# A change to a kernel

A Trainium2 kernel in Tile for eight cores. Each change is traced through the code before it is run; then its result is given, and at the end why.

## The inputs

From the reference program:

~~~python
kernel_name = 'mk_seq_preln_d1_jaxref_r8_f2696e'
_drawn_inputs = setup_float32
def setup_float32(seed: int=0):
    np.random.seed(seed)
    _w = jnp.asarray
    def _L0_attn_setup():
        import jax, jax.numpy as jnp
        import numpy as np
        NUM_HEADS = 16
        HIDDEN = 128
        HEAD = HIDDEN // NUM_HEADS
        key = jax.random.key(0)
        k1, k2 = jax.random.split(key)
        embeddings = jax.random.normal(k1, (4, 256, HIDDEN), dtype=jnp.float32)
        w_qkv = jax.random.normal(k2, (HIDDEN, 3 * HIDDEN), dtype=jnp.float32) * (1.0 / np.sqrt(HIDDEN))
        return {'embeddings': embeddings, 'w_qkv': w_qkv}
    _L0_attn_in = _L0_attn_setup()
    def _L0_ffn_setup():
        import jax, jax.numpy as jnp
        import numpy as np
        EPS = 1e-09
        key = jax.random.key(0)
        k1, k2, k3, k4 = jax.random.split(key, 4)
        B, T, H, D, E = (2, 256, 128, 128, 8)
        x = jax.random.normal(k1, (B, T, H), dtype=jnp.float32)
        gate_w = jax.random.normal(k2, (E, H), dtype=jnp.float32) * 0.02
        gate_up_proj = jax.random.normal(k3, (E, H, 2 * D), dtype=jnp.float32) * 0.02
        down_proj = jax.random.normal(k4, (E, D, H), dtype=jnp.float32) * 0.02
        return {'x': x, 'gate_w': gate_w, 'gate_up_proj': gate_up_proj, 'down_proj': down_proj}
    _L0_ffn_in = _L0_ffn_setup()
    _d = {'L0_attn_embeddings': _L0_attn_in['embeddings'], 'L0_attn_w_qkv': _L0_attn_in['w_qkv'], 'L0_ffn_gate_w': _L0_ffn_in['gate_w'], 'L0_ffn_gate_up_proj': _L0_ffn_in['gate_up_proj'], 'L0_ffn_down_proj': _L0_ffn_in['down_proj']}
    _x0 = _d['L0_attn_embeddings']
    _d['L0_attn_embeddings'] = jax.random.normal(jax.random.fold_in(jax.random.key(0), 1), (16, 512, 128), dtype=_x0.dtype)
    del _x0
    return _d
def setup_float32(seed=0):
    import zlib
    import numpy as np
    out = dict(_drawn_inputs(seed))
    spreads = {}
    factors = {'L0_ffn_gate_w': 8.0, 'L0_ffn_gate_up_proj': 8.0, 'L0_ffn_down_proj': 8.0}
    for name, (base, spread) in spreads.items():
        noise = np.random.default_rng([zlib.crc32(name.encode()), seed]).standard_normal(out[name].shape)
        drawn = base * np.exp(spread * noise) if base else spread * noise
        out[name] = jnp.asarray(drawn.astype(out[name].dtype))
    for name, factor in factors.items():
        out[name] = (out[name] * factor).astype(out[name].dtype)
    return out
def setup_inputs():
    return {k: jnp.asarray(v).astype(jnp.bfloat16) for k, v in setup_float32(0).items()}
~~~

## The kernel

This version passes the check below.

~~~python
import math
import concourse.bass as bass
from concourse import mybir
from concourse.masks import make_identity
F32 = mybir.dt.float32
BF16 = mybir.dt.bfloat16
ACT = mybir.ActivationFunctionType
ALU = mybir.AluOpType
AX = mybir.AxisListType
ENG = mybir.EngineType
NCORE = 8
H = 16
D = 8
HID = 128
NE = 8
SCALE = 1.0 / math.sqrt(128.0)
GROUPS = [list(range(8))]
BLOCKS = [(0, 0, 2), (0, 2, 2), (1, 0, 2), (1, 2, 2)]
def input_shard_spec():
    return {"L0_attn_embeddings": (("core_a", "core_b", "hbm"), None, None)}
def kernel(tc, ins, outs):
    nc = tc.nc
    x_d = ins["L0_attn_embeddings"]
    w_d = ins["L0_attn_w_qkv"]
    gw_d = ins["L0_ffn_gate_w"]
    gu_d = ins["L0_ffn_gate_up_proj"]
    dp_d = ins["L0_ffn_down_proj"]
    out_d = outs[0]
    PSUM = bass.MemoryType.PSUM
    DRAM = bass.MemoryType.DRAM
    with (
        tc.tile_pool(name="const", bufs=1) as cp,
        tc.tile_pool(name="work", bufs=2) as wp,
        tc.tile_pool(name="pt", bufs=5) as pp,
        tc.tile_pool(name="dr", bufs=2, space=DRAM) as drp,
        tc.tile_pool(name="ps_s", bufs=2, space=PSUM) as ps_s,
        tc.tile_pool(name="ps_f", bufs=2, space=PSUM) as ps_f,
        tc.tile_pool(name="ps_o", bufs=1, space=PSUM) as ps_o,
        tc.tile_pool(name="ps_m", bufs=1, space=PSUM) as ps_m,
    ):
        x_sb = cp.tile([128, 2, 4, HID], BF16, name="x_sb")
        xr = x_d.rearrange("b (p t) h -> p b t h", t=4)
        nc.sync.dma_start(out=x_sb[:, 0], in_=xr[:, 0])
        w_sb = cp.tile([128, 384], BF16, name="w_sb")
        nc.scalar.dma_start(out=w_sb[:], in_=w_d[:, :])
        nc.sync.dma_start(out=x_sb[:, 1], in_=xr[:, 1])
        gw_sb = cp.tile([NE, HID], BF16, name="gw_sb")
        nc.sync.dma_start(out=gw_sb[:], in_=gw_d[:, :])
        gu_sb = cp.tile([128, NE, 256], BF16, name="gu_sb")
        nc.sync.dma_start(out=gu_sb[:], in_=gu_d.rearrange("e h q -> h e q"))
        dp_sb = cp.tile([128, NE, HID], BF16, name="dp_sb")
        nc.sync.dma_start(out=dp_sb[:], in_=dp_d.rearrange("e q h -> q e h"))
        epsb = cp.tile([128, 1], F32, name="epsb")
        nc.vector.memset(epsb[:], 1e-5)
        idb = cp.tile([128, 128], BF16, name="idb")
        idf = cp.tile([128, 128], F32, name="idf")
        mask = cp.tile([128, H], F32, name="mask")
        nhalf = cp.tile([128, 8], F32, name="nhalf")
        vaug = cp.tile([128, 2, 4, H, 9], BF16, name="vaug")
        make_identity(nc, idb[:])
        nc.gpsimd.memset(mask[:], 1.0)
        nc.gpsimd.affine_select(
            out=mask[:], in_=mask[:], compare_op=ALU.is_ge, fill=0.0, base=0,
            pattern=[[-8, H]], channel_multiplier=1,
        )
        nc.gpsimd.affine_select(
            out=mask[:], in_=mask[:], compare_op=ALU.is_ge, fill=0.0, base=7,
            pattern=[[8, H]], channel_multiplier=-1,
        )
        nc.gpsimd.memset(nhalf[:], -0.5)
        nc.gpsimd.memset(vaug[:], 1.0)
        make_identity(nc, idf[:])
        kT = [cp.tile([128, 512], BF16, name=f"kT{b}") for b in range(2)]
        qT = [cp.tile([128, 512], BF16, name=f"qT{b}") for b in range(2)]
        qm = [[cp.tile([128, 512], BF16, name=f"qm{b}_{h}") for h in range(H)] for b in range(2)]
        xnT = [cp.tile([128, 512], BF16, name=f"xnT{b}") for b in range(2)]
        gwT = cp.tile([128, NE], F32, name="gwT")
        def ln_stats(src, nt):
            st = wp.tile([128, nt, 6], F32, name=f"st{nt}")
            mv = wp.tile([128, nt, 2], F32, name=f"mv{nt}")
            for t in range(nt):
                nc.vector.bn_stats(st[:, t, :], src[:, t, :])
            for t in range(nt):
                nc.vector.bn_aggr(mv[:, t, :], st[:, t, :])
            return mv
        def ln_rstd_pool(mv, nt):
            rs = wp.tile([128, nt], F32, name=f"rs{nt}")
            nc.gpsimd.tensor_scalar(rs[:], mv[:, :, 1], 1e-5, None, op0=ALU.add)
            nc.gpsimd.tensor_tensor(out=rs[:], in0=rs[:], in1=nhalf[:, :nt], op=ALU.pow)
            return rs
        def ln_rstd_act(mv, nt):
            rs = wp.tile([128, nt], F32, name=f"rs{nt}")
            nc.scalar.activation(rs[:], mv[:, :, 1], ACT.Sqrt, bias=epsb[:])
            nc.vector.reciprocal(rs[:], rs[:])
            return rs
        def ln_apply(xn, src, mv, rs, t):
            nc.vector.tensor_scalar(
                xn, src, mv[:, t, 0:1], rs[:, t : t + 1], op0=ALU.subtract, op1=ALU.mult
            )
        def stage_a(b):
            S = {}
            def stats():
                S["mv"] = ln_stats(x_sb[:, b], 4)
                S["rs"] = ln_rstd_act(S["mv"], 4) if b == 0 else ln_rstd_pool(S["mv"], 4)
                S["xn"] = wp.tile([128, 4, HID], BF16, name="xn")
            def trans():
                for t in range(4):
                    ln_apply(S["xn"][:, t, :], x_sb[:, b, t, :], S["mv"], S["rs"], t)
                tp = ps_m.tile([128, 512], BF16, name="tp", tag="m")
                for t in range(4):
                    nc.tensor.transpose(tp[:, t * 128 : (t + 1) * 128], S["xn"][:, t, :], idb[:])
                nc.vector.tensor_copy(xnT[b][:], tp[:])
            def qk():
                kp = ps_f.tile([128, 512], F32, name="kp", tag="f")
                nc.tensor.matmul(kp[:], w_sb[:, 128:256], xnT[b][:], start=True, stop=True)
                qp = ps_m.tile([128, 512], F32, name="qp", tag="m")
                nc.tensor.matmul(qp[:], w_sb[:, 0:128], xnT[b][:], start=True, stop=True)
                if b == 0:
                    nc.scalar.copy(kT[b][:], kp[:])
                else:
                    nc.vector.tensor_copy(kT[b][:], kp[:])
                nc.vector.tensor_copy(qT[b][:], qp[:])
            def v():
                vp = ps_f.tile([128, 4, H, D], F32, name="vp", tag="f")
                for t in range(4):
                    nc.tensor.matmul(
                        vp[:, t], xnT[b][:, t * 128 : (t + 1) * 128], w_sb[:, 256:384],
                        start=True, stop=True,
                    )
                nc.vector.tensor_copy(vaug[:, b, :, :, 0:8], vp[:])
            return stats, trans, qk, v
        def make_mask(b, h, eng):
            eng.tensor_scalar(
                qm[b][h][:], qT[b][:], mask[:, h : h + 1], 1.0, op0=ALU.mult, op1=ALU.mult
            )
        def attn_slot(blk, i, o_ps):
            b, t0, nt = BLOCKS[blk]
            q0, nq = t0 * 128, nt * 128
            nh = 2 // nt
            heads = [i * nh + j for j in range(nh)]
            s_ps = ps_s.tile([128, nh, 4, nq], F32, name=f"s_ps{nt}", tag="s")
            for j, h in enumerate(heads):
                for kc in range(4):
                    nc.tensor.matmul(
                        s_ps[:, j, kc], kT[b][:, kc * 128 : (kc + 1) * 128],
                        qm[b][h][:, q0 : q0 + nq], start=True, stop=True,
                    )
            p = pp.tile([128, nh, 4, nq], BF16, name=f"p{nt}", tag="p")
            nc.scalar.activation(p[:], s_ps[:], ACT.Exp, scale=SCALE)
            def pv():
                for j, h in enumerate(heads):
                    for qt in range(nt):
                        for kc in range(4):
                            nc.tensor.matmul(
                                o_ps[:, qt, h, :], p[:, j, kc, qt * 128 : (qt + 1) * 128],
                                vaug[:, b, kc, h, :],
                                start=(h == 0 and qt == 0 and kc == 0), stop=(kc == 3),
                                skip_group_check=True,
                            )
            return pv
        class Post:
            def __init__(self, blk, o_ps, last):
                self.b, self.t0, self.nt = BLOCKS[blk]
                self.o_ps, self.last = o_ps, last
                self.tok = self.nt * 128
                self.ne = 2 // self.nt
                self.gu, self.tbs = {}, {}
            def norm(self):
                nt, o_ps = self.nt, self.o_ps
                rec = wp.tile([128, nt, H], F32, name=f"rec{nt}")
                nc.vector.reciprocal(rec[:], o_ps[:, :, :, 8])
                ctx = wp.tile([128, nt, H, D], F32, name=f"ctx{nt}")
                nc.vector.tensor_tensor(
                    out=ctx[:], in0=o_ps[:, :, :, 0:8],
                    in1=rec[:].unsqueeze(3).to_broadcast([128, nt, H, D]), op=ALU.mult,
                )
                self.x1 = wp.tile([128, nt, HID], F32, name=f"x1{nt}", bufs=3)
                nc.vector.tensor_tensor(
                    out=self.x1[:], in0=ctx[:].rearrange("p t h d -> p t (h d)"),
                    in1=x_sb[:, self.b, self.t0 : self.t0 + nt, :], op=ALU.add,
                )
                self.mv = ln_stats(self.x1, nt)
                self.rs = ln_rstd_pool(self.mv, nt)
            def ln2(self):
                nt = self.nt
                h2 = wp.tile([128, nt, HID], F32, name=f"h2{nt}")
                for t in range(nt):
                    ln_apply(h2[:, t, :], self.x1[:, t, :], self.mv, self.rs, t)
                hp = ps_m.tile([128, nt * 128], F32, name=f"hp{nt}", tag="m")
                for t in range(nt):
                    nc.tensor.transpose(hp[:, t * 128 : (t + 1) * 128], h2[:, t, :], idf[:])
                self.h2T32 = wp.tile([128, nt * 128], F32, name=f"h2T32{nt}")
                nc.vector.tensor_copy(self.h2T32[:], hp[:])
                self.h2T = wp.tile([128, nt * 128], BF16, name=f"h2T{nt}")
                nc.vector.tensor_copy(self.h2T[:], self.h2T32[:])
            def logits(self):
                nt = self.nt
                bc = [128, nt, NE]
                lg = ps_m.tile([128, nt, NE], F32, name=f"lg{nt}", tag="m")
                for t in range(nt):
                    nc.tensor.matmul(
                        lg[:, t, :], self.h2T32[:, t * 128 : (t + 1) * 128], gwT[:],
                        start=True, stop=True,
                    )
                mx = wp.tile([128, nt], F32, name=f"mx{nt}")
                nc.vector.tensor_reduce(out=mx[:], in_=lg[:], op=ALU.max, axis=AX.X)
                self.sh = sh = wp.tile(bc, F32, name=f"sh{nt}")
                nc.vector.tensor_tensor(
                    out=sh[:], in0=lg[:], in1=mx[:].unsqueeze(2).to_broadcast(bc), op=ALU.subtract
                )
            def route(self):
                nt = self.nt
                bc = [128, nt, NE]
                pe = wp.tile(bc, F32, name=f"pe{nt}")
                nc.scalar.activation(pe[:], self.sh[:], ACT.Exp)
                sm = wp.tile([128, nt], F32, name=f"sm{nt}")
                nc.vector.tensor_reduce(out=sm[:], in_=pe[:], op=ALU.add, axis=AX.X)
                nc.vector.reciprocal(sm[:], sm[:])
                pn = wp.tile(bc, F32, name=f"pn{nt}")
                nc.vector.tensor_tensor(
                    out=pn[:], in0=pe[:], in1=sm[:].unsqueeze(2).to_broadcast(bc), op=ALU.mult
                )
                top = wp.tile([128, nt, 8], F32, name=f"top{nt}")
                for t in range(nt):
                    nc.vector.max(out=top[:, t, :], in_=pn[:, t, :])
                s2 = wp.tile([128, nt], F32, name=f"s2{nt}")
                nc.vector.scalar_tensor_tensor(
                    out=s2[:], in0=top[:, :, 0], scalar=1e-9, in1=top[:, :, 1],
                    op0=ALU.add, op1=ALU.add,
                )
                nc.vector.reciprocal(s2[:], s2[:])
                nc.vector.memset(top[:, :, 2:8], -1.0)
                rem = wp.tile(bc, F32, name=f"rem{nt}")
                for t in range(nt):
                    nc.vector.match_replace(
                        out=rem[:, t, :], in_to_replace=top[:, t, :],
                        in_values=pn[:, t, :], imm_value=0.0,
                    )
                sel = wp.tile(bc, F32, name=f"sel{nt}")
                nc.vector.tensor_tensor(out=sel[:], in0=pn[:], in1=rem[:], op=ALU.subtract)
                nc.vector.tensor_tensor(
                    out=sel[:], in0=sel[:], in1=s2[:].unsqueeze(2).to_broadcast(bc), op=ALU.mult
                )
                s3 = wp.tile([128, nt], F32, name=f"s3{nt}")
                nc.vector.tensor_reduce(out=s3[:], in_=sel[:], op=ALU.add, axis=AX.X)
                nc.vector.tensor_scalar(s3[:], s3[:], 1e-9, None, op0=ALU.add)
                nc.vector.reciprocal(s3[:], s3[:])
                self.r = wp.tile([128, NE, nt], BF16, name=f"r{nt}")
                nc.vector.scalar_tensor_tensor(
                    out=self.r[:].rearrange("p e t -> p t e"), in0=sel[:], scalar=0.5,
                    in1=s3[:].unsqueeze(2).to_broadcast(bc),
                    op0=ALU.mult, op1=ALU.mult,
                )
                self.c = wp.tile([128, NE, self.tok], BF16, name=f"c{nt}")
            def rbc_dma(self):
                nt = self.nt
                rt = ps_m.tile([NE * nt, 128], BF16, name=f"rt{nt}", tag="m")
                nc.tensor.transpose(rt[:], self.r[:].rearrange("p e t -> p (e t)"), idb[:])
                rts = wp.tile([NE * nt, 128], BF16, name=f"rts{nt}")
                nc.vector.tensor_copy(rts[:], rt[:])
                rd = drp.tile([NE * nt, 128], BF16, name=f"rd{nt}")
                nc.sync.dma_start(out=rd[:], in_=rts[:])
                self.rb = wp.tile([128, NE, self.tok], BF16, name=f"rb{nt}")
                nc.sync.dma_start(
                    out=self.rb[:].rearrange("p e q -> p (e q)"),
                    in_=rd[:].rearrange("a q -> (a q)").unsqueeze(0).to_broadcast([128, NE * self.tok]),
                )
            def rbc_pe(self):
                nt, n = self.nt, 2 * self.ne
                self.rb = []
                per = 4 // self.nt
                for i in range(NE // per):
                    rb = ps_s.tile([128, per, self.tok], F32, name=f"rbp{nt}", tag="s")
                    for e in range(per):
                        for t in range(nt):
                            nc.tensor.matmul(
                                rb[:, e, t * 128 : (t + 1) * 128],
                                self.r[:, i * per + e, t : t + 1].to_broadcast([128, 128]), idb[:],
                                start=True, stop=True,
                            )
                    self.rb += [rb[:, k * n : (k + 1) * n, :] for k in range(per // n)]
            def gu_mm(self, i, w, gu=None):
                ne, tok = self.ne, self.tok
                if w == 0:
                    if gu is None:
                        gu = ps_f.tile([128, 2, ne, tok], F32, name=f"gu{self.nt}", tag="f")[:]
                    self.gu[i] = gu
                for j in range(ne):
                    nc.tensor.matmul(
                        self.gu[i][:, w, j], gu_sb[:, i * ne + j, w * 128 : (w + 1) * 128],
                        self.h2T[:], start=True, stop=True,
                    )
            def glu(self, i):
                ne, tok, gu = self.ne, self.tok, self.gu[i]
                th = wp.tile([128, ne, tok], BF16, name="th", tag="th")
                nc.scalar.activation(th[:], gu[:, 0], ACT.Tanh, scale=0.5)
                ta = wp.tile([128, ne, tok], BF16, name="ta", tag="ta")
                nc.vector.scalar_tensor_tensor(
                    out=ta[:], in0=th[:], scalar=1.0, in1=gu[:, 0], op0=ALU.add, op1=ALU.mult
                )
                if i % 2 == 0:
                    self.tbs[i // 2] = wp.tile([128, 2, ne, tok], BF16, name="tb", tag="tb", bufs=6)
                nc.vector.tensor_tensor(
                    out=self.tbs[i // 2][:, i % 2], in0=ta[:], in1=gu[:, 1], op=ALU.mult
                )
            def group(self, i, gu=None):
                self.gu_mm(i, 0, gu)
                self.gu_mm(i, 1, gu)
                self.glu(i)
            def scale(self, i, eng):
                n = 2 * self.ne
                sl = slice(i * n, (i + 1) * n)
                rb = self.rb[i] if isinstance(self.rb, list) else self.rb[:, sl, :]
                eng.tensor_tensor(
                    out=self.c[:, sl, :], in0=self.tbs[i][:].rearrange("p a e q -> p (a e) q"),
                    in1=rb, op=ALU.mult,
                )
            def down(self):
                for t in range(self.nt):
                    self.down_mm(t)
                self.emit()
            def down_mm(self, t):
                nt = self.nt
                if t == 0:
                    self.dn = ps_m.tile([128, nt, HID], F32, name=f"dn{nt}", tag="m")
                dn = self.dn
                if True:
                    for e in range(NE):
                        nc.tensor.matmul(
                            dn[:, t, :], self.c[:, e, t * 128 : (t + 1) * 128], dp_sb[:, e, :],
                            start=(e == 0), stop=(e == NE - 1),
                        )
            def emit(self):
                nt, dn = self.nt, self.dn
                ob = wp.tile([128, nt * HID], BF16, name=f"ob{nt}")
                nc.vector.tensor_tensor(
                    out=ob[:], in0=self.x1[:].rearrange("p t h -> p (t h)"),
                    in1=dn[:].rearrange("p t h -> p (t h)"), op=ALU.add,
                )
                every = wp.tile([128, NCORE, nt * HID], BF16, name=f"every{nt}")
                with tc.collective(replica_groups=GROUPS, shared_outs=[every[:]], sems=1) as cc:
                    (recv,) = cc.sems
                    inc = cc.remote_dma_broadcast_einops(
                        every[:], ob[:], remote_sem=recv, repeat="R p f -> S p R f"
                    )
                    cc.wait_inc(recv, inc, acquire=[every[:]])
                ov = out_d.rearrange("(r b) (p t) h -> b p r t h", b=2, t=4)
                nc.sync.dma_start(
                    out=ov[self.b, :, :, self.t0 : self.t0 + nt, :],
                    in_=every[:].rearrange("p r (t h) -> p r t h", h=HID),
                )
        a0 = stage_a(0)
        a1 = stage_a(1)
        slots = [(blk, i) for blk in range(len(BLOCKS)) for i in range(8 * BLOCKS[blk][2])]
        pending = []
        sched = {}
        def at(s, f):
            sched.setdefault(s, []).append(f)
        with tc.manual_schedule(engines={ENG.PE, ENG.Activation}):
            for f in a0[:3]:
                f()
            for h in range(3):
                make_mask(0, h, nc.vector)
            for s, (blk, i) in enumerate(slots):
                nt = BLOCKS[blk][2]
                if i == 0:
                    o_ps = ps_o.tile([128, nt, H, 9], F32, name=f"o_ps{nt}", tag="o")
                pv = attn_slot(blk, i, o_ps)
                if s == 0:
                    a0[3]()
                if s < 13:
                    make_mask(0, s + 3, nc.vector)
                if s == 2:
                    gwp = ps_m.tile([128, NE], BF16, name="gwp", tag="m")
                    nc.tensor.transpose(gwp[:], gw_sb[:], idb[0:NE, 0:NE])
                    nc.vector.tensor_copy(gwT[:], gwp[:])
                if s in (3, 5, 7, 9):
                    a1[(s - 3) // 2]()
                if 12 <= s < 28:
                    make_mask(1, s - 12, nc.gpsimd)
                if len(pending) == 2:
                    pending.pop(0)()
                pending.append(pv)
                for f in sched.pop(s, []):
                    f()
                if i == 8 * nt - 1 and blk < len(BLOCKS) - 1:
                    P = Post(blk, o_ps, False)
                    at(s + 2, P.norm)
                    at(s + 6, P.ln2)
                    at(s + 8, P.logits)
                    at(s + 10, P.route)
                    at(s + 14, P.rbc_dma)
                    nu = 4 * nt
                    for g in range(nu):
                        k = s + 8 + (3 * g + 1) // 2
                        at(k, lambda P=P, g=g: P.gu_mm(g, 0))
                        at(k, lambda P=P, g=g: P.gu_mm(g, 1))
                        at(k + 1, lambda P=P, g=g: P.glu(g))
                    for g in range(nu // 2):
                        at(max(s + 20, s + 8 + 3 * g + 4), lambda P=P, g=g: P.scale(g, nc.gpsimd))
                    for t in range(nt):
                        at(s + 26 + t, lambda P=P, t=t: P.down_mm(t))
                    at(s + 26 + nt, P.emit)
            for pv in pending:
                pv()
            for s in sorted(sched):
                for f in sched[s]:
                    f()
            P = Post(len(BLOCKS) - 1, o_ps, True)
            P.norm()
            P.ln2()
            P.logits()
            for g in range(2 * P.nt):
                P.group(g)
            P.route()
            for g in range(2 * P.nt, 4 * P.nt):
                P.group(g)
            P.rbc_pe()
            for g in range(2 * P.nt):
                P.scale(g, nc.vector)
            P.down()
~~~

## The check

Each version is built for the chip and then run in the instruction-level simulator with its race detector on. The run must end, and the outputs must be finite and agree with the reference within bounds. A version can fail by a data race, a semaphore race, a deadlock, NaN or inf, wrong values, a read of memory that it has not written, or a refusal by the build. The simulator fills memory that was never written with NaN and refuses most reads of bytes that still belong to an earlier tile. Tile gives a tile its slot at its first write; tiles of one tag take their slots in the order in which the code first writes them, while other ready work may be reordered; a deadlock over slots is found when the kernel is built. The race detector takes semaphore waits and drains, with what follows from them, as order. Queue order serves between TensorE's matmuls and transposes, except in the row-tile case below; on another engine it does not order a compute instruction's write after an earlier compute instruction's read, whatever the distance. It also counts as data races, when nothing orders them, two engines on one PSUM bank and 32-partition quadrant, reads included; two matmuls from different row tiles of one tiling mode into one bank and quadrant; and two Pool instructions in which different Q7 cores both read or both write the same 16 partitions, the cores being counted from each operand's start partition. A wait on an engine's compute instruction covers its earlier compute instructions. Most reads of SBUF or PSUM bytes last written under another tensor's name are refused, padding included.

## Change 1, to the kernel above

~~~diff
--- before.py
+++ after.py
@@ -15,6 +15,7 @@
 NE = 8
 SCALE = 1.0 / math.sqrt(128.0)
 GROUPS = [list(range(8))]
+F2MAX = 40.0
 BLOCKS = [(0, 0, 2), (0, 2, 2), (1, 0, 2), (1, 2, 2)]
 def input_shard_spec():
     return {"L0_attn_embeddings": (("core_a", "core_b", "hbm"), None, None)}
@@ -50,31 +51,155 @@
         nc.sync.dma_start(out=gu_sb[:], in_=gu_d.rearrange("e h q -> h e q"))
         dp_sb = cp.tile([128, NE, HID], BF16, name="dp_sb")
         nc.sync.dma_start(out=dp_sb[:], in_=dp_d.rearrange("e q h -> q e h"))
+        warm = cp.tile([128, 512], BF16, name="warm")
         epsb = cp.tile([128, 1], F32, name="epsb")
-        nc.vector.memset(epsb[:], 1e-5)
+        thr = cp.tile([1, 1], F32, name="thr")
+        nhalf = cp.tile([128, 8], F32, name="nhalf")
+        vaug = cp.tile([128, 2, 4, H, 9], BF16, name="vaug")
+        vsafe = cp.tile([128, 2, 4, H, 9], BF16, name="vsafe")
         idb = cp.tile([128, 128], BF16, name="idb")
         idf = cp.tile([128, 128], F32, name="idf")
         mask = cp.tile([128, H], F32, name="mask")
-        nhalf = cp.tile([128, 8], F32, name="nhalf")
-        vaug = cp.tile([128, 2, 4, H, 9], BF16, name="vaug")
+        bd = cp.tile([128, H, D], F32, name="bd")
+        xres = cp.tile([128, 2, 4, HID], F32, name="xres")
+        nc.vector.memset(warm[:], 0.0)
+        nc.vector.memset(epsb[:], 1e-5)
+        nc.vector.memset(thr[:], -F2MAX)
+        nc.vector.memset(nhalf[:], -0.5)
+        nc.vector.memset(vaug[:, :, :, :, 8:9], 1.0)
+        def head_select(t, pat):
+            nc.gpsimd.memset(t, 1.0)
+            nc.gpsimd.affine_select(
+                out=t, in_=t, compare_op=ALU.is_ge, fill=0.0, base=0,
+                pattern=[[-8, H]] + pat, channel_multiplier=1,
+            )
+            nc.gpsimd.affine_select(
+                out=t, in_=t, compare_op=ALU.is_ge, fill=0.0, base=7,
+                pattern=[[8, H]] + pat, channel_multiplier=-1,
+            )
+        head_select(mask[:], [])
+        head_select(bd[:], [[0, D]])
         make_identity(nc, idb[:])
-        nc.gpsimd.memset(mask[:], 1.0)
-        nc.gpsimd.affine_select(
-            out=mask[:], in_=mask[:], compare_op=ALU.is_ge, fill=0.0, base=0,
-            pattern=[[-8, H]], channel_multiplier=1,
-        )
-        nc.gpsimd.affine_select(
-            out=mask[:], in_=mask[:], compare_op=ALU.is_ge, fill=0.0, base=7,
-            pattern=[[8, H]], channel_multiplier=-1,
-        )
-        nc.gpsimd.memset(nhalf[:], -0.5)
-        nc.gpsimd.memset(vaug[:], 1.0)
-        make_identity(nc, idf[:])
+        nc.gpsimd.tensor_copy(xres[:, 0], x_sb[:, 0])
+        nc.gpsimd.tensor_copy(xres[:, 1], x_sb[:, 1])
         kT = [cp.tile([128, 512], BF16, name=f"kT{b}") for b in range(2)]
         qT = [cp.tile([128, 512], BF16, name=f"qT{b}") for b in range(2)]
         qm = [[cp.tile([128, 512], BF16, name=f"qm{b}_{h}") for h in range(H)] for b in range(2)]
         xnT = [cp.tile([128, 512], BF16, name=f"xnT{b}") for b in range(2)]
         gwT = cp.tile([128, NE], F32, name="gwT")
+        def warm_pe(n):
+            for _ in range(n):
+                wps = ps_s.tile([128, 512], F32, name="wps", tag="s")
+                nc.tensor.matmul(wps[:], warm[:, 0:128], warm[:], start=True, stop=True)
+        def guard_gram():
+            gp = ps_f.tile([128, 2, 128], F32, name="gp", tag="f")
+            for i in range(2):
+                wi = w_sb[:, i * 128 : (i + 1) * 128]
+                nc.tensor.matmul(gp[:, i], wi, wi, start=True, stop=True)
+            g0 = wp.tile([128, 128], F32, name="g0")
+            nc.scalar.copy(g0[:], gp[:, 0])
+            return gp, g0
+        def guard_norms(gp, g0):
+            g1 = wp.tile([128, 128], F32, name="g1")
+            nc.vector.tensor_tensor(out=g1[:], in0=g0[:], in1=gp[:, 1], op=ALU.mult)
+            g2 = wp.tile([128, 128], F32, name="g2")
+            gr = wp.tile([128, 1], F32, name="gr")
+            nc.vector.scalar_tensor_tensor(
+                out=g2[:], in0=g1[:], scalar=1.0, in1=bd[:].rearrange("p h d -> p (h d)"),
+                op0=ALU.mult, op1=ALU.mult, accum_out=gr[:],
+            )
+            fp = ps_f.tile([1, H], F32, name="fp", tag="f")
+            nc.tensor.matmul(fp[:], gr[:], mask[:], start=True, stop=True)
+            return fp
+        def guard_flag(fp):
+            scr = wp.tile([1, H], F32, name="scr")
+            flag = wp.tile([1, 1], F32, name="flag")
+            nc.scalar.activation(scr[:], fp[:], ACT.Relu, bias=thr[:], accum_out=flag[:])
+            return flag
+        def safe_attention():
+            sp = wp
+            xnTs = cp.tile([128, 2, 512], BF16, name="xnTs")
+            kTs = cp.tile([128, 2, 512], BF16, name="kTs")
+            qTs = cp.tile([128, 2, 512], BF16, name="qTs")
+            att = cp.tile([128, 2, 4, HID], F32, name="att")
+            nc.gpsimd.memset(vsafe[:], 1.0)
+            for b in range(2):
+                for t in range(4):
+                    xt = x_sb[:, b, t, :]
+                    junk = sp.tile([128, HID], F32, name="junk")
+                    xc = sp.tile([128, HID], F32, name="xc")
+                    nm = sp.tile([128, 1], F32, name="nm")
+                    var = sp.tile([128, 1], F32, name="var")
+                    xn = sp.tile([128, HID], BF16, name="xns")
+                    nc.scalar.activation(junk[:], xt, ACT.Copy, scale=-1.0 / HID, accum_out=nm[:])
+                    nc.scalar.activation(xc[:], xt, ACT.Identity, bias=nm[:])
+                    nc.scalar.activation(
+                        junk[:], xc[:], ACT.Square, scale=1.0 / math.sqrt(HID), accum_out=var[:]
+                    )
+                    nc.gpsimd.tensor_scalar(var[:], var[:], 1e-5, None, op0=ALU.add)
+                    nc.gpsimd.tensor_tensor(out=var[:], in0=var[:], in1=nhalf[:, 0:1], op=ALU.pow)
+                    nc.gpsimd.tensor_scalar(xn[:], xc[:], var[:, 0:1], None, op0=ALU.mult)
+                    tp = ps_m.tile([128, 128], BF16, name="tps", tag="m")
+                    nc.tensor.transpose(tp[:], xn[:], idb[:])
+                    nc.scalar.copy(xnTs[:, b, t * 128 : (t + 1) * 128], tp[:])
+                for dst, c0 in ((qTs, 0), (kTs, 128)):
+                    pr = ps_f.tile([128, 512], F32, name="prs", tag="f")
+                    nc.tensor.matmul(
+                        pr[:], w_sb[:, c0 : c0 + 128], xnTs[:, b, :], start=True, stop=True
+                    )
+                    nc.scalar.copy(dst[:, b, :], pr[:])
+                vp = ps_f.tile([128, 4, H, D], F32, name="vps", tag="f")
+                for t in range(4):
+                    nc.tensor.matmul(
+                        vp[:, t], xnTs[:, b, t * 128 : (t + 1) * 128], w_sb[:, 256:384],
+                        start=True, stop=True,
+                    )
+                nc.scalar.copy(vsafe[:, b, :, :, 0:8], vp[:])
+            with tc.For_i(0, H, 1) as h:
+                for b in range(2):
+                    qh = sp.tile([128, 512], BF16, name="qhs")
+                    mh = sp.tile([128, 1], F32, name="mhs")
+                    vh = sp.tile([128, 4, 9], BF16, name="vhs")
+                    oh = sp.tile([128, 4, D], F32, name="ohs")
+                    nc.gpsimd.tensor_copy(mh[:], mask[:, bass.ds(h, 1)])
+                    nc.gpsimd.tensor_copy(vh[:], vsafe[:, b, :, bass.ds(h, 1), :])
+                    nc.gpsimd.tensor_scalar(qh[:], qTs[:, b, :], mh[:, 0:1], None, op0=ALU.mult)
+                    for t in range(4):
+                        s_ps = ps_f.tile([128, 512], F32, name="sps", tag="f")
+                        nc.tensor.matmul(
+                            s_ps[:], qh[:, t * 128 : (t + 1) * 128], kTs[:, b, :],
+                            start=True, stop=True,
+                        )
+                        sc = sp.tile([128, 512], F32, name="scs")
+                        nc.scalar.mul(sc[:], s_ps[:], SCALE)
+                        ng = sp.tile([128, 1], F32, name="ngs")
+                        nc.vector.tensor_reduce(out=ng[:], in_=sc[:], op=ALU.max, axis=AX.X)
+                        nc.vector.tensor_scalar(ng[:], ng[:], -1.0, None, op0=ALU.mult)
+                        p = sp.tile([128, 512], BF16, name="pss")
+                        nc.scalar.activation(p[:], sc[:], ACT.Exp, bias=ng[:])
+                        tp = ps_m.tile([128, 512], BF16, name="tps", tag="m")
+                        for kc in range(4):
+                            ks = slice(kc * 128, (kc + 1) * 128)
+                            nc.tensor.transpose(tp[:, ks], p[:, ks], idb[:])
+                        pT = sp.tile([128, 512], BF16, name="pTs")
+                        nc.scalar.copy(pT[:], tp[:])
+                        op = ps_o.tile([128, 9], F32, name="ops", tag="o")
+                        for kc in range(4):
+                            nc.tensor.matmul(
+                                op[:], pT[:, kc * 128 : (kc + 1) * 128], vh[:, kc, :],
+                                start=(kc == 0), stop=(kc == 3),
+                            )
+                        dr = sp.tile([128, 1], F32, name="drs")
+                        nc.vector.reciprocal(dr[:], op[:, 8:9])
+                        nc.vector.tensor_scalar(
+                            oh[:, t, :], op[:, 0:8], dr[:, 0:1], None, op0=ALU.mult
+                        )
+                    nc.gpsimd.tensor_copy(
+                        att[:, b].rearrange("p t (h d) -> p t h d", d=D)[:, :, bass.ds(h, 1), :],
+                        oh[:].unsqueeze(2),
+                    )
+            nc.gpsimd.tensor_tensor(out=xres[:], in0=xres[:], in1=att[:], op=ALU.add)
+            nc.gpsimd.memset(w_sb[:], 0.0)
         def ln_stats(src, nt):
             st = wp.tile([128, nt, 6], F32, name=f"st{nt}")
             mv = wp.tile([128, nt, 2], F32, name=f"mv{nt}")
@@ -97,41 +222,47 @@
             nc.vector.tensor_scalar(
                 xn, src, mv[:, t, 0:1], rs[:, t : t + 1], op0=ALU.subtract, op1=ALU.mult
             )
-        def stage_a(b):
-            S = {}
-            def stats():
-                S["mv"] = ln_stats(x_sb[:, b], 4)
-                S["rs"] = ln_rstd_act(S["mv"], 4) if b == 0 else ln_rstd_pool(S["mv"], 4)
-                S["xn"] = wp.tile([128, 4, HID], BF16, name="xn")
-            def trans():
+        class StageA:
+            def __init__(self, b):
+                self.b = b
+            def stats(self):
+                self.mv = ln_stats(x_sb[:, self.b], 4)
+            def rstd(self):
+                self.rs = (ln_rstd_act if self.b == 0 else ln_rstd_pool)(self.mv, 4)
+            def apply(self):
+                self.xn = wp.tile([128, 4, HID], BF16, name="xn")
                 for t in range(4):
-                    ln_apply(S["xn"][:, t, :], x_sb[:, b, t, :], S["mv"], S["rs"], t)
+                    ln_apply(self.xn[:, t, :], x_sb[:, self.b, t, :], self.mv, self.rs, t)
+            def trans(self):
                 tp = ps_m.tile([128, 512], BF16, name="tp", tag="m")
                 for t in range(4):
-                    nc.tensor.transpose(tp[:, t * 128 : (t + 1) * 128], S["xn"][:, t, :], idb[:])
-                nc.vector.tensor_copy(xnT[b][:], tp[:])
-            def qk():
-                kp = ps_f.tile([128, 512], F32, name="kp", tag="f")
-                nc.tensor.matmul(kp[:], w_sb[:, 128:256], xnT[b][:], start=True, stop=True)
-                qp = ps_m.tile([128, 512], F32, name="qp", tag="m")
-                nc.tensor.matmul(qp[:], w_sb[:, 0:128], xnT[b][:], start=True, stop=True)
-                if b == 0:
-                    nc.scalar.copy(kT[b][:], kp[:])
-                else:
-                    nc.vector.tensor_copy(kT[b][:], kp[:])
-                nc.vector.tensor_copy(qT[b][:], qp[:])
-            def v():
-                vp = ps_f.tile([128, 4, H, D], F32, name="vp", tag="f")
+                    nc.tensor.transpose(tp[:, t * 128 : (t + 1) * 128], self.xn[:, t, :], idb[:])
+                self.tp = tp
+            def trans_copy(self):
+                nc.vector.tensor_copy(xnT[self.b][:], self.tp[:])
+            def qk(self):
+                b = self.b
+                self.qp = ps_m.tile([128, 512], F32, name="qp", tag="m")
+                nc.tensor.matmul(self.qp[:], w_sb[:, 0:128], xnT[b][:], start=True, stop=True)
+                self.kp = ps_f.tile([128, 512], F32, name="kp", tag="f")
+                nc.tensor.matmul(self.kp[:], w_sb[:, 128:256], xnT[b][:], start=True, stop=True)
+            def q_copy(self, sl):
+                nc.vector.tensor_copy(qT[self.b][:, sl], self.qp[:, sl])
+            def k_copy(self, copy, sl):
+                copy(kT[self.b][:, sl], self.kp[:, sl])
+            def v(self):
+                self.vp = ps_f.tile([128, 4, H, D], F32, name="vp", tag="f")
                 for t in range(4):
                     nc.tensor.matmul(
-                        vp[:, t], xnT[b][:, t * 128 : (t + 1) * 128], w_sb[:, 256:384],
+                        self.vp[:, t], xnT[self.b][:, t * 128 : (t + 1) * 128], w_sb[:, 256:384],
                         start=True, stop=True,
                     )
-                nc.vector.tensor_copy(vaug[:, b, :, :, 0:8], vp[:])
-            return stats, trans, qk, v
-        def make_mask(b, h, eng):
+            def v_copy(self):
+                nc.vector.tensor_copy(vaug[:, self.b, :, :, 0:8], self.vp[:])
+        LO, HI, ALL = slice(0, 256), slice(256, 512), slice(0, 512)
+        def make_mask(b, h, eng, sl):
             eng.tensor_scalar(
-                qm[b][h][:], qT[b][:], mask[:, h : h + 1], 1.0, op0=ALU.mult, op1=ALU.mult
+                qm[b][h][:, sl], qT[b][:, sl], mask[:, h : h + 1], 1.0, op0=ALU.mult, op1=ALU.mult
             )
         def attn_slot(blk, i, o_ps):
             b, t0, nt = BLOCKS[blk]
@@ -177,15 +308,17 @@
                 self.x1 = wp.tile([128, nt, HID], F32, name=f"x1{nt}", bufs=3)
                 nc.vector.tensor_tensor(
                     out=self.x1[:], in0=ctx[:].rearrange("p t h d -> p t (h d)"),
-                    in1=x_sb[:, self.b, self.t0 : self.t0 + nt, :], op=ALU.add,
+                    in1=xres[:, self.b, self.t0 : self.t0 + nt, :], op=ALU.add,
                 )
                 self.mv = ln_stats(self.x1, nt)
                 self.rs = ln_rstd_pool(self.mv, nt)
             def ln2(self):
                 nt = self.nt
-                h2 = wp.tile([128, nt, HID], F32, name=f"h2{nt}")
+                self.h2 = h2 = wp.tile([128, nt, HID], F32, name=f"h2{nt}")
                 for t in range(nt):
                     ln_apply(h2[:, t, :], self.x1[:, t, :], self.mv, self.rs, t)
+            def ln2_t(self):
+                nt, h2 = self.nt, self.h2
                 hp = ps_m.tile([128, nt * 128], F32, name=f"hp{nt}", tag="m")
                 for t in range(nt):
                     nc.tensor.transpose(hp[:, t * 128 : (t + 1) * 128], h2[:, t, :], idf[:])
@@ -349,66 +482,101 @@
                     out=ov[self.b, :, :, self.t0 : self.t0 + nt, :],
                     in_=every[:].rearrange("p r (t h) -> p r t h", h=HID),
                 )
-        a0 = stage_a(0)
-        a1 = stage_a(1)
+        a0, a1 = StageA(0), StageA(1)
+        with tc.manual_schedule():
+            warm_pe(6)
+            gp, g0 = guard_gram()
+            warm_pe(4)
+            a0.stats()
+            a0.rstd()
+            fp = guard_norms(gp, g0)
+            flag = guard_flag(fp)
+            warm_pe(2)
+            a0.apply()
+            a0.trans()
+        unsafe = nc.values_load(
+            flag[:].bitcast(mybir.dt.int32), engines=(ENG.PE, ENG.Activation, ENG.DVE, ENG.Pool, ENG.SP)
+        )
+        with tc.If(unsafe > 0):
+            safe_attention()
         slots = [(blk, i) for blk in range(len(BLOCKS)) for i in range(8 * BLOCKS[blk][2])]
         pending = []
         sched = {}
-        def at(s, f):
-            sched.setdefault(s, []).append(f)
-        with tc.manual_schedule(engines={ENG.PE, ENG.Activation}):
-            for f in a0[:3]:
+        hold = set()
+        def at(s, f, pri=1):
+            sched.setdefault(s, []).append((pri, f))
+        def run_at(s):
+            for _, f in sorted(sched.pop(s, []), key=lambda e: e[0]):
                 f()
-            for h in range(3):
-                make_mask(0, h, nc.vector)
+        def gw():
+            gwp = ps_m.tile([128, NE], BF16, name="gwp", tag="m")
+            nc.tensor.transpose(gwp[:], gw_sb[:], idb[0:NE, 0:NE])
+            nc.vector.tensor_copy(gwT[:], gwp[:])
+        with tc.manual_schedule():
+            a0.trans_copy()
+            a0.qk()
+            a0.k_copy(nc.scalar.copy, LO)
+            a0.k_copy(nc.scalar.copy, HI)
+            a0.q_copy(LO)
+            make_mask(0, 0, nc.vector, LO)
+            make_mask(0, 1, nc.vector, LO)
+            make_identity(nc, idf[:])
+            at(0, lambda: (a0.v(), a0.q_copy(HI), make_mask(0, 2, nc.vector, LO), make_mask(0, 3, nc.vector, LO), a0.v_copy()))
+            for h in range(4, H):
+                at(h - 3, lambda h=h: make_mask(0, h, nc.vector, LO))
+            at(1, a1.stats)
+            at(2, a1.rstd)
+            at(4, a1.apply)
+            at(5, a1.trans)
+            at(6, a1.trans_copy)
+            at(7, a1.qk)
+            at(8, lambda: a1.q_copy(ALL))
+            at(9, lambda: a1.k_copy(nc.vector.tensor_copy, ALL))
+            at(10, a1.v)
+            at(11, a1.v_copy)
+            at(12, gw)
+            for h in range(H):
+                at(3 + h // 2, lambda h=h: make_mask(0, h, nc.gpsimd, HI))
+                at(11 + h, lambda h=h: make_mask(1, h, nc.gpsimd, ALL))
             for s, (blk, i) in enumerate(slots):
                 nt = BLOCKS[blk][2]
                 if i == 0:
                     o_ps = ps_o.tile([128, nt, H, 9], F32, name=f"o_ps{nt}", tag="o")
                 pv = attn_slot(blk, i, o_ps)
-                if s == 0:
-                    a0[3]()
-                if s < 13:
-                    make_mask(0, s + 3, nc.vector)
-                if s == 2:
-                    gwp = ps_m.tile([128, NE], BF16, name="gwp", tag="m")
-                    nc.tensor.transpose(gwp[:], gw_sb[:], idb[0:NE, 0:NE])
-                    nc.vector.tensor_copy(gwT[:], gwp[:])
-                if s in (3, 5, 7, 9):
-                    a1[(s - 3) // 2]()
-                if 12 <= s < 28:
-                    make_mask(1, s - 12, nc.gpsimd)
-                if len(pending) == 2:
+                pending.append(pv)
+                n = 0 if s in hold else 1 if len(pending) < 5 else 2
+                while n and len(pending) > 2:
                     pending.pop(0)()
-                pending.append(pv)
-                for f in sched.pop(s, []):
-                    f()
+                    n -= 1
+                run_at(s)
                 if i == 8 * nt - 1 and blk < len(BLOCKS) - 1:
                     P = Post(blk, o_ps, False)
-                    at(s + 2, P.norm)
+                    hold.update({s + 3, s + 4})
+                    at(s + 2, P.norm, 0)
                     at(s + 6, P.ln2)
-                    at(s + 8, P.logits)
-                    at(s + 10, P.route)
-                    at(s + 14, P.rbc_dma)
+                    at(s + 7, P.ln2_t)
+                    at(s + 9, P.logits)
+                    at(s + 11, P.route)
+                    at(s + 15, P.rbc_dma)
                     nu = 4 * nt
                     for g in range(nu):
-                        k = s + 8 + (3 * g + 1) // 2
+                        k = s + 9 + (3 * g + 1) // 2
                         at(k, lambda P=P, g=g: P.gu_mm(g, 0))
                         at(k, lambda P=P, g=g: P.gu_mm(g, 1))
                         at(k + 1, lambda P=P, g=g: P.glu(g))
                     for g in range(nu // 2):
-                        at(max(s + 20, s + 8 + 3 * g + 4), lambda P=P, g=g: P.scale(g, nc.gpsimd))
+                        at(s + 22 + g, lambda P=P, g=g: P.scale(g, nc.gpsimd))
                     for t in range(nt):
-                        at(s + 26 + t, lambda P=P, t=t: P.down_mm(t))
-                    at(s + 26 + nt, P.emit)
+                        at(s + 27 + t, lambda P=P, t=t: P.down_mm(t))
+                    at(s + 27 + nt, P.emit)
             for pv in pending:
                 pv()
             for s in sorted(sched):
-                for f in sched[s]:
-                    f()
+                run_at(s)
             P = Post(len(BLOCKS) - 1, o_ps, True)
             P.norm()
             P.ln2()
+            P.ln2_t()
             P.logits()
             for g in range(2 * P.nt):
                 P.group(g)
~~~

### Trace

1. Hunks, in diff order.
 - Constants: `F2MAX`; new const tiles `warm`, `thr`, `vsafe`, `bd`, `xres`. `vaug` is set only in column 8 on DVE. `idf` moves later.
 - Guard helpers: `warm_pe` (tag "s"), `guard_gram` and `guard_norms` (tag "f"), `guard_flag`.
 - `safe_attention`: tags "m", "f", "o", a `For_i`, and writes to `vsafe`, `xres`, `w_sb`.
 - `StageA` splits stage A into pieces; `make_mask` gains a slice.
 - `Post.norm` adds `xres`; `ln2` is split into `ln2` and `ln2_t`.
 - Main body: a first scheduled region, `values_load`, `tc.If`, then a new slot loop with `hold`, priorities and a new rule for popping `pending`.

2. Space. PSUM: `s_ps` is 1*4*256*4 = 4096 B, two banks, times 2 = 4 banks. ps_f has 2, ps_o 1 (2*16*9*4 = 1152 B), ps_m 1, total 8. New tiles fit these slots: `wps` 2048 B, `gp` 1024 B, `vps` 2048 B, `ops` 36 B. The const additions are near 18 KiB, `xres` and `att` being 4096 B each, beside roughly 50 KiB of const. There is no space trouble.

3. Is every byte of `vaug` written before PV? Column 8 comes from `nc.vector.memset(vaug[:, :, :, :, 8:9], 1.0)` and columns 0:8 from `v_copy`. For b=0 that is in `at(0)`; the first PV is emitted at slot 2. For b=1 it is at slot 11, used from block 2 onwards. Closed.

4. The guard. `bd` applies both selects, with patterns `[[-8,H],[0,D]]` and `[[8,H],[0,D]]`, leaving the 8x8 diagonal blocks. `gr` sums each row, and `mask` sums the rows per head into [1,16]. Each head sums the product of two Gram blocks; columns of w have squared norm near 1, so the sum is about 8 plus small cross terms, under 40. Relu gives 0, and `unsafe > 0` is false. GpSimd touches no PSUM here, and each DVE product takes at most one PSUM tensor (`in1=gp[:, 1]`). Closed.

5. Does `tp` cross the If? `a0.trans()` writes it in tag "m" (bufs=1), `tps` inside the If wants the same slot, and `a0.trans_copy()` follows in the code. That copy needs only `tp` and writes `xnT[0]`, which the If never touches. Whether it may be placed ahead of the If depends on the builder, which is not printed. This remains a possible slot deadlock, not an established one.

6. Masks. Slot i of block 0 reads head i in LO. Heads 0 and 1 are made before the loop, 2 and 3 at slot 0, head h at slot h-3, so head 15 at slot 12. HI masks on Pool are issued at 3+h//2, up to slot 10, and block 1 begins at slot 16. `qT` HI is copied at slot 0. Masks for b=1 run from slot 11 to 26, after `q_copy(ALL)` at 8, and block 2 begins at 32. `gwT` is written at 12; logits first run at 15+9 = 24. `idf` is made before the loop and first used at 22. Each consumer follows its writer.

7. Now the PV queue. Lines: `pending.append(pv)`, `n = 0 if s in hold else 1 if len(pending) < 5 else 2`, `while n and len(pending) > 2: pending.pop(0)()`.
 - Slot 0: length 1. Slot 1: length 2. Slot 2: length 3, one pop (pv0), leaving {1,2}.
 - Middle trip, slot 15: {14,15} remain.
 - Block 0 ends with s=15; `hold` gains 18 and 19, and norm is put at 17.
 - Slot 16 pops 14. Slot 17 pops 15, leaving {16,17}; then `run_at(17)` runs P.norm. All sixteen heads of block 0 are written. Good.

8. Next block, by number.
 - Slot 18: held, {16,17,18}. Slot 19: held, {16,17,18,19}.
 - Slot 20: length 5, n=2, pops 16 and 17, leaving {18,19,20}.
 - Slot 21: length 4, below 5, n=1, pops 18, leaving {19,20,21}.
 - Each following slot goes 3, 4, 3. The queue never returns to 2.
 - Slot 31, head 15 of block 1: {29,30,31}. Norm for block 1 is put at 33.
 - Slot 32 pops 29. Slot 33 has length 4, n=1, pops 30, leaving {31,32,33}. Then `run_at(33)` runs norm.

9. Is pv31 ahead of that norm in any other way? It is popped only in the loop: slots 34 and 35 are held, so it leaves at slot 36. Norm does `nc.vector.reciprocal(rec[:], o_ps[:, :, :, 8])` and reads `o_ps[:, :, :, 0:8]`, over all 16 heads. Head 15 of block 1's `o_ps` has no earlier writer in the code. Dependencies follow traced order, so pv31 becomes a write after that read, and nothing holds norm back for it.

10. What do those bytes hold? `ps_o` has bufs=1, so the slot previously held block 0's `o_ps`. The tile took the slot at pv16's write. `start=(h == 0 and qt == 0 and kc == 0)` clears written-bits over the bank, not data, as the PSUM page of the Trainium skill states. Head 15's columns, 2 query tiles of 9, thus carry block 0's values without a write under the new tile. The simulator refuses such a read. Had it been permitted, block 1's head 15 would be wrong.

11. Could an earlier failure come from `p`, with bufs=5? At slot 36 five entries {31..35} are pending, and the exp of slot 36 needs a sixth tile. Its slot is freed by pv31, which stands on PE after slot 36's QK matmuls. Those need only the `s_ps` buffer freed by exp34. pv31 does not need exp36, so ACT waits and PE proceeds. There is no cycle when order is kept per engine. If the builder allocated strictly in global code order it would stop there; the printed lines do not show that.

12. Remaining places. `xres` is filled on Pool from `x_sb` before norm reads it. Moving `scale` to s+22+g keeps it after `glu` (the last at s+9+11+1 = s+21) and after `rbc_dma` at s+15; `down_mm` is at s+27, after the last scale at s+25. `ln2_t` uses `self.h2` from the previous slot.

13. Weighing. The certain fault is that norm of block 1 is emitted at slot 33 while pv31 is still pending, on every schedule. It recurs for block 2 at slot 49, where pv47 is still queued. The two slot-deadlock suspicions (`tp` over the If, the sixth `p`) remain only possible. The forecast is a refused read of head 15's `o_ps` bytes, never written under that tile.

Verdict before the run: it reads memory that it has not written, or goes out of bounds (chance of passing: 4 in 100).

### Result

The version read memory that it had not written, or went out of bounds.

~~~text
concourse.bass_interp.WorkerFailure: Worker process crashed during simulation: 1 (exit code 1), 2 (exit code 1), 3 (exit code 1), 4 (exit code 1), 5 (exit code 1), 6 (exit code 1), 7 (exit code 1), 8 (exit code 1)
Worker 1 raised RuntimeError: Attempt to read data for psum tensor o_ps2_953 (id: 79) accessed memory that's potentially conflicting with
- o_ps2_647 (line 544, id: 56)
(The other workers' errors are in this exception's `raised`, and on stderr.)
~~~

## Trying a fix

Steps 8 to 10 found it: o_ps2_953 (id 79) is likely block 1's tile and o_ps2_647 (id 56) block 0's. The line `n = 0 if s in hold else 1 if len(pending) < 5 else 2` must drain the held backlog to two entries; the norm at 49 is cured too.

~~~diff
--- before.py
+++ after.py
@@ -545,5 +545,5 @@
                 pv = attn_slot(blk, i, o_ps)
                 pending.append(pv)
-                n = 0 if s in hold else 1 if len(pending) < 5 else 2
+                n = 0 if s in hold else 2
                 while n and len(pending) > 2:
                     pending.pop(0)()
~~~

After the holds the queue goes 5 to 3 at slot 20 and 4 to 2 at slot 21, then stays at 2. Slots 33 and 49 therefore pop pv31 and pv47 before their norms. At most five `p` tiles are live, which matches bufs=5, and the holds remain. No space changes. A later race or value fault hidden by the crash, around the guard or the split stage A, is the main risk left. Chance of passing: 86 in 100.

The patched version passed the check.

The run confirms the drain order; the patched version was not run on a chip. It cures the fault and keeps the holds. It gives up only the single-pop case, so slot 21 issues two PVs. "then stays at 2" is false: slots 34, 35, 50 and 51 are held as well, and the queue grows to four again before it drains. The run did not test the `tc.If` arm's values, since its guard stays at zero.

## Why change 1 failed

The rule, from the check's text, is that most reads of SBUF or PSUM bytes last written under another tensor's name are refused. The original kernel popped whenever two were pending, so the PV of slot s came out at s+2, before norm; those of slots 62 and 63 came out after the loop, before the last norm.

On a chip (not run) the failing version's norm would use block 0's head 15: the PSUM page says `first_mm` clears bits, not data.

The trace in hindsight. The forecast was right. Steps 7 to 9 decided it by counting the queue, and step 10 gives the stale tile. Steps 5 and 11 left doubts that rested on unprinted builder behaviour. The build reached simulation, so neither became a build-time slot deadlock here. The patched version still has the `tp` lines of step 5. It does not have step 11's sixth `p`: at slot 36 only {32,33,34,35} are pending before the new entry, so the fifth buffer serves. Step 13's second occurrence, pv47 at slot 49, counts out correctly, but the failing run stopped before reaching it.

To carry over. When a software queue may be held and then drained at a variable rate, run its length by hand past the hold to the next fixed consumer slot, and check that it is no longer there than the lag which that slot allows.
